# A change to a kernel

A Trainium2 kernel in raw Bass. Each change is traced through the code before it is run; then its result is given, and at the end why.

## The inputs

From the reference program:

~~~python
kernel_name = 'mk_gnn_ffn_d2_gnn_r8_5fb8da'
~~~

The reference program's inputs, by name, type and shape:

~~~text
x: float32 [6250, 256]
src: int32 [100000]
dst: int32 [100000]
L0_gnn_weight: float32 [256, 256]
L0_gnn_attn_l: float32 [4, 64]
L0_gnn_attn_r: float32 [4, 64]
L0_ffn_router_w1: float32 [256, 128]
L0_ffn_router_b1: float32 [128]
L0_ffn_router_w2: float32 [128, 6]
L0_ffn_router_b2: float32 [6]
L0_ffn_expert_w1: float32 [6, 256, 256]
L0_ffn_expert_b1: float32 [6, 256]
L0_ffn_expert_w2: float32 [6, 256, 256]
L0_ffn_expert_b2: float32 [6, 256]
L0_ffn_expert_w3: float32 [6, 256, 256]
L0_ffn_expert_b3: float32 [6, 256]
L1_gnn_W: float32 [256, 256]
L1_gnn_att_src: float32 [4, 64]
L1_gnn_att_dst: float32 [4, 64]
L1_gnn_bias: float32 [256]
L1_ffn_Wg: float32 [256, 8]
L1_ffn_bg: float32 [8]
L1_ffn_W1: float32 [8, 256, 1024]
L1_ffn_b1: float32 [8, 1024]
L1_ffn_W2: float32 [8, 1024, 256]
L1_ffn_b2: float32 [8, 256]
~~~

## The kernel

This version passes the check below. Parts that the changes do not touch are left out, as marked.

~~~python
import concourse.bass as bass
from concourse import mybir
from contextlib import ExitStack
F32 = mybir.dt.float32
I32 = mybir.dt.int32
F32R = mybir.dt.float32r
BF16 = mybir.dt.bfloat16
ALU = mybir.AluOpType
ACT = mybir.ActivationFunctionType
AX = mybir.AxisListType
P = 128
NODES, DIM = 6250, 256
EDGES = 100000
HEADS, CH = 4, 64
TILES = -(-NODES // P)
TAIL = NODES - (TILES - 1) * P
BODY = 7
TRIPS = TILES // BODY
assert TRIPS * BODY == TILES
KC = DIM // P
EPS = 1e-5
MT = 256
# ... lines 23 to 26 left out
NODEROWS = TILES * P
MAXT = -(-NODES // MT)
CAP = (MAXT + 1) * MT
NT = (2 * NODES) // MT + E1 + 2
# ... lines 31 to 34 left out
OFFS = (0, 6 * P, 12 * P)
# ... lines 36 to 49 left out
def freed(eng, sem, n):
    eng.wait_ge(sem, n + 1)
class Chain:
    def __init__(self, eng, sem, base=0):
        self.eng, self.sem, self.base, self.n = eng, sem, base, 0
    def mark(self, ins):
        self.n += 1
        ins.then_inc(self.sem, 1)
    def settle(self):
        self.eng.wait_ge(self.sem, self.base + self.n)
    def link(self, ins):
        self.mark(ins)
        self.settle()
def gnn_moe(nc, out, x, src, dst, L0_gnn_weight, L0_gnn_attn_l, L0_gnn_attn_r, L0_ffn_router_w1, L0_ffn_router_b1, L0_ffn_router_w2, L0_ffn_router_b2, L0_ffn_expert_w1, L0_ffn_expert_b1, L0_ffn_expert_w2, L0_ffn_expert_b2, L0_ffn_expert_w3, L0_ffn_expert_b3, L1_gnn_W, L1_gnn_att_src, L1_gnn_att_dst, L1_gnn_bias, L1_ffn_Wg, L1_ffn_bg, L1_ffn_W1, L1_ffn_b1, L1_ffn_W2, L1_ffn_b2, upto=99):
    with ExitStack() as whole:
        K = Shared()
        K.nc = nc
# ... lines 67 to 72 left out
            def sem(name, indirect=False):
                if indirect:
                    return whole.enter_context(nc.semaphore(f"{tag}_{name}"))
                used.append(stack.enter_context(nc.semaphore(f"{tag}_{name}")))
                return used[-1]
# ... lines 78 to 85 left out
        K.tools = tools
        sb, pb, sem = tools(whole, "g")
        def dram(name, shape, dt=F32):
            return nc.dram_tensor(name, shape, dt, kind="Internal").ap()
        K.T0 = dram("xt_ar", [TILES * P, DIM + 4])
        K.AL = dram("al", [TILES * P, 4])
        K.T1 = dram("h_as", [TILES * P, DIM + 4])
        K.XS = dram("slot_rows", [DUMP + 2 * P, WIDE])
        K.YS = dram("expert_out", [YDUMP + (max(E0, E1) + 1) * MT, DIM])
        K.SRCP = dram("src_padded", [EDGES + SE], I32)
        K.DSTP = dram("dst_padded", [EDGES + SE])
        K.GR = dram("granule_range", [2, NGRAN])
        K.RT = dram("tile_range", [TILES, 2])
        K.X = sb("x", [P, TILES, DIM])
        K.ident = sb("ident", [P, P])
        K.iota = sb("iota", [P, 512])
        K.pid = sb("pid", [P, 1])
        K.valid = sb("valid", [P, 1])
        K.valids = sb("valids", [P, TILES, 1])
        K.dump = sb("dump", [P, TILES, 2])
        K.vneg = sb("vneg", [P, 1])
        K.eps = sb("eps", [P, 1])
        K.tri = sb("tri", [P, P], BF16)
        K.ones = sb("ones", [P, P], BF16)
        K.onesf = sb("onesf", [P, max(TILES, NT)])
        K.POS = sb("slot_of", [P, TILES, 2], I32)
        K.WT = sb("weight_of", [P, TILES, 2])
        K.TE = sb("slot_tiles", [P, NT, 6], I32)
        K.PADS = sb("pads", [P, E1], I32)
        K.LAST = sb("last_pair", [P, 1], I32)
        K.ET = sb("edge_steps", [1, TILES, 3], I32)
        K.AD = sb("as_ad", [P, TILES, 8])
        K.dstI = sb("dst_first", [P, TILES], I32)
        K.srcI = sb("src_first", [P, TILES], I32)
# ... lines 120 to 135 left out
def setup(K, x, src, dst):
    nc = K.nc
    with ExitStack() as stack:
        sb, pb, sem = K.tools(stack, "s")
# ... lines 140 to 151 left out
        with nc.Block() as block:
            @block.gpsimd
            def _(gp):
# ... lines 155 to 157 left out
                nc.gpsimd.memset(K.ident[:, :], 0.0).then_inc(made, 1)
                nc.gpsimd.memset(K.ones[:, :], 1.0).then_inc(made, 1)
# ... lines 160 to 206 left out
            def _(act):
                act.dma_start(K.SRCP[0:EDGES].rearrange("(p e) -> p e", p=EROWS),
                              src.rearrange("(p e) -> p e", p=EROWS)).then_inc(stored, 16)
# ... lines 210 to 212 left out
                for k in range(2):
                    a = k * NODEROWS + NODES
                    act.dma_start(K.YS[a:(k + 1) * NODEROWS, :], zero[0:NODEROWS - NODES, :]).then_inc(stored, 16)
# ... lines 216 to 221 left out
def edge_ranges(K):
    nc = K.nc
    with ExitStack() as stack:
        sb, pb, sem = K.tools(stack, "er")
# ... lines 226 to 229 left out
        last = sb("last", [TILES, 1])
# ... lines 231 to 240 left out
        with nc.Block() as block:
# ... lines 242 to 255 left out
            def _(v):
                ch = Chain(v, step)
# ... lines 258 to 260 left out
                ch.link(nc.vector.tensor_scalar(last[:, :], first[:, :], float(P - 1), None, ALU.add))
                ch.link(nc.vector.tensor_scalar(hi[:, :], hi[:, :], first[:, 0:1], None, ALU.is_ge))
                ch.link(nc.vector.scalar_tensor_tensor(hi[:, :], lo[:, :], last[:, 0:1], hi[:, :], ALU.is_le, ALU.mult))
# ... lines 264 to 273 left out
                assert ch.n == 13
# ... lines 275 to 279 left out
def project(K, tag, pre, gat_weights=None, router=None, gate=None):
    nc = K.nc
    with ExitStack() as stack:
        sb, pb, sem = K.tools(stack, tag)
        routed = not gat_weights
        NC = DIM + 8 if gat_weights else (E0 if router else E1)
        stats = sb("stats", [P, BODY, 6])
        mv = sb("mv", [P, BODY, 2])
        std = sb("std", [P, BODY, 1])
        rstd = sb("rstd", [P, BODY, 1])
        yg = sb("yg", [P, BODY, DIM])
        yT = sb("yT", [P, BODY, KC, P])
        og = sb("og", [P, BODY, NC])
        w = sb("w", [P, KC, R0 if router else NC])
        if gat_weights:
            att = sb("att", [P, 2, DIM])
            prod = sb("prod", [P, 2, DIM])
        else:
            bias = sb("bias", [P, NC])
            E = NC
            Y = sb("Y", [P, TILES, WIDE])
            token = sb("token", [P, TILES])
            lg = sb("lg", [P, BODY, E])
# ... lines 303 to 308 left out
            Mb = sb("Mb", [P, BODY, E], BF16)
            before = sb("before", [P, E], BF16)
# ... lines 311 to 313 left out
            pr = pb("pr", [P, 512])
        if router:
            w2 = sb("w2", [P, NC])
            rb1 = sb("rb1", [P, 1])
            rhT = sb("rhT", [P, BODY, P])
            pR = [pb(f"pR{n}", [P, 512]) for n in range(2)]
        if pre == "attn0":
            rows = sb("rows", [P, BODY, DIM + 4])
            left = sb("left", [P, BODY, 4])
# ... lines 323 to 326 left out
        if pre == "combine":
            rows = sb("rows", [P, 2, BODY, DIM])
        pT = [pb(f"pT{n}", [P, 512]) for n in range(2)]
        pO = [pb(f"pO{n}", [P, 512]) for n in range(2)]
        w_in = sem("w_in")
        w_ready = sem("w_ready")
# ... lines 333 to 338 stand in the diff
        stats_ready = sem("stats_ready")
        std_ready = sem("std_ready")
        y_ready = sem("y_ready")
        y_kept = sem("y_kept")
        pT_ready = sem("pT_ready")
        yT_ready = sem("yT_ready")
        pR_ready = sem("pR_ready")
        rh_ready = sem("rh_ready")
        pO_ready = sem("pO_ready")
        o_ready = sem("o_ready")
# ... lines 349 to 355 left out
        masks = sem("masks")
        ranks = sem("ranks")
        slots_ready = sem("slots_ready")
        moved = sem("moved")
        sent = [sem(f"sent{k}", indirect=True) for k in range(2)] if routed else None
        count_in = sem("count_in")
        lifts = (rows_used, o_ready, pT_ready, y_kept, pO_ready, yT_ready, rh_ready, og_free)
        if routed:
# ... lines 364 to 376 left out
        def tables(ch):
            V = nc.vector
            v = ch.eng
            WT = K.WT
            v.sem_inc(count_in, 1)
            V.tensor_tensor(WT[:, :, 1:2], WT[:, :, 1:2], WT[:, :, 0:1], ALU.subtract).then_inc(exp_in, 1)
            ch.mark(V.tensor_scalar(kt[:, :], K.iota[:, 0:MAXT], float(MT), None, ALU.mult))
            ch.mark(V.tensor_scalar(tj[:, :], K.iota[:, 0:NT], float(MT), None, ALU.mult))
            v.wait_ge(ranks, TRIPS + 1)
            ch.link(V.tensor_copy(cnt[:, :], pr[:, 0:E]))
            ch.mark(V.tensor_tensor(K.PADS[:, 0:E], cnt[:, :], region[:, :], ALU.add))
            ch.link(V.tensor_tensor(cmp[:, :, :], cnt[:, :].rearrange("p (e o) -> p e o", o=1).to_broadcast([P, E, MAXT]),
                                    kt[:, :].rearrange("p (o k) -> p o k", o=1).to_broadcast([P, E, MAXT]), ALU.is_gt))
            ch.link(V.tensor_reduce(nt[:, :].rearrange("p (e o) -> p e o", o=1), cmp[:, :, :], AX.X, ALU.add))
            ch.mark(V.tensor_scalar(skip[:, :], nt[:, :], -float(MT), float(CAP), ALU.mult, ALU.add))
            ch.link(V.tensor_tensor_scan(end[:, :], K.onesf[:, 0:E], nt[:, :], 0.0, ALU.mult, ALU.add))
            ch.mark(V.tensor_scalar(c2[:, 1:NT], K.iota[:, 1:NT], 2.0, end[:, E - 1:E], ALU.mult, ALU.is_lt))
            ch.mark(V.tensor_scalar(ended[:, :], end[:, :], end[:, E - 1:E], None, ALU.is_lt))
            ch.link(V.tensor_tensor(cj[:, :, :], end[:, :].rearrange("p (o e) -> p o e", o=1).to_broadcast([P, NT, E]),
                                    K.iota[:, 0:NT].rearrange("p (j o) -> p j o", o=1).to_broadcast([P, NT, E]), ALU.is_le))
            ch.mark(V.tensor_reduce(half[:, :], c2[:, 1:NT], AX.X, ALU.add))
            ch.mark(V.tensor_reduce(final[:, :], ended[:, :], AX.X, ALU.add))
            ch.link(V.tensor_reduce(te[:, :, 0:1], cj[:, :, :], AX.X, ALU.add))
            ch.mark(V.tensor_copy(K.LAST[:, :], half[:, :]))
            ch.link(V.tensor_tensor(cj[:, :, :], cj[:, :, :], skip[:, :].rearrange("p (o e) -> p o e", o=1).to_broadcast([P, NT, E]), ALU.mult))
            ch.mark(V.tensor_scalar(te[:, :, 0], te[:, :, 0], final[:, 0:1], None, ALU.min))
            ch.link(V.tensor_reduce(te[:, :, 1:2], cj[:, :, :], AX.X, ALU.add))
            ch.link(V.tensor_tensor(te[:, :, 1], te[:, :, 1], tj[:, :], ALU.add))
            ch.mark(V.tensor_scalar(te[:, :, 1], te[:, :, 1], float(E * CAP), None, ALU.min))
            for n, at in ((2, 2), (1, 4)):
                ch.mark(V.memset(te[:, 0:n, at:at + 1], 1.0))
                ch.mark(V.tensor_tensor(te[:, n:NT, at], te[:, n:NT, 0], te[:, 0:NT - n, 0], ALU.not_equal))
            ch.settle()
            for at, less in ((2, -1.0), (4, 0.0)):
                ch.mark(V.tensor_tensor_scan(te[:, :, at + 1], K.onesf[:, 0:NT], te[:, :, at], less, ALU.mult, ALU.add))
            ch.settle()
            ch.mark(V.tensor_copy(K.TE[:, :, :], te[:, :, :]))
            v.wait_ge(exp_out, TRIPS + 1 if router else 1)
            ch.link(V.tensor_scalar(WT[:, :, 0:1], WT[:, :, 1:2], 1.0, None, ALU.add))
            ch.link(V.reciprocal(WT[:, :, 0:1], WT[:, :, 0:1]))
            ch.mark(V.tensor_tensor(WT[:, :, 1:2], WT[:, :, 1:2], WT[:, :, 0:1], ALU.mult))
# ... lines 418 to 429 stand in the diff
            @block.sync
            def _(sp):
                if gat_weights:
                    wd, first, second = gat_weights
                    for k in range(KC):
                        sp.dma_start(w[:, k, 0:DIM], wd[k * P:(k + 1) * P, :]).then_inc(w_in, 16)
                    for n, a in enumerate((first, second)):
                        sp.dma_start(att[:, n, :], a.rearrange("h c -> (h c)").partition_broadcast(P)).then_inc(w_in, 16)
                elif router:
                    r1, b1, r2, b2 = router
                    sp.dma_start(w[:, :, :], r1.rearrange("(k p) n -> p k n", p=P)).then_inc(w_in, 16)
                    sp.dma_start(rb1[:, :], b1.rearrange("(p o) -> p o", o=1)).then_inc(w_in, 16)
                    sp.dma_start(w2[:, :], r2).then_inc(w_in, 16)
                    sp.dma_start(bias[:, :], b2.partition_broadcast(P)).then_inc(w_in, 16)
                else:
                    wg, bg = gate
                    sp.dma_start(w[:, :, :], wg.rearrange("(k p) n -> p k n", p=P)).then_inc(w_in, 16)
                    sp.dma_start(bias[:, :], bg.partition_broadcast(P)).then_inc(w_in, 16)
# ... lines 448 to 458 stand in the diff
                            sp.dma_start(K.T0[bass.ds(r0, BODY * P), :].rearrange("(t p) c -> p t c", p=P),
                                         og[:, :, 0:DIM + 4]).then_inc(stored, 16)
                            sp.dma_start(K.AL[bass.ds(r0, BODY * P), :].rearrange("(t p) c -> p t c", p=P),
                                         og[:, :, DIM + 4:DIM + 8]).then_inc(stored, 16)
                        else:
                            sp.dma_start(K.T1[bass.ds(r0, BODY * P), :].rearrange("(t p) c -> p t c", p=P),
# ... lines 465 to 468 left out
            def _(gp):
                lift(gp, lifts)
                if routed:
                    nc.gpsimd.iota(token[:, :], pattern=[[P, TILES]], base=0, channel_multiplier=1,
                                   allow_small_or_imprecise_dtypes=True).then_inc(token_made, 1)
                def gather(i):
                    for j in range(BODY):
                        t = i * BODY + j
                        freed(gp, rows_used, max(0, t - BODY + 1))
                        gp.indirect_dma_start(rows[:, j, :], None, K.T0,
                                              bass.IndirectOffsetOnAxis(ap=K.dstI[:, t:t + 1], axis=0)).then_inc(gathered[j], 16)
                        gp.indirect_dma_start(left[:, j, :], None, K.AL,
                                              bass.IndirectOffsetOnAxis(ap=K.srcI[:, t:t + 1], axis=0)).then_inc(gathered[j], 16)
                def scatter(i, k):
                    gp.wait_ge(slots_ready, i + 1)
                    freed(gp, y_kept, (i + 1) * BODY)
                    if k == 1:
                        gp.wait_ge(moved, i + 1)
# ... lines 487 to 494 stand in the diff
                        scatter(i - late, 0)
                    if routed and 0 <= i - late - 1 < TRIPS:
                        scatter(i - late - 1, 1)
                if routed:
                    for k in range(2):
                        gp.wait_ge(sent[k], 16 * TILES)
            @block.vector
            def _(v):
                if gat_weights:
                    ch = Chain(v, w_ready)
                    v.wait_ge(w_in, 16 * n_w)
                    for k in range(KC):
                        ch.link(nc.vector.tensor_tensor(prod[:, :, :], att[:, :, :],
                                                        w[:, k:k + 1, 0:DIM].to_broadcast([P, 2, DIM]), ALU.mult))
                        ch.link(nc.vector.tensor_reduce(w[:, k, DIM:DIM + 8],
                                                        prod[:, :, :].rearrange("p n (h c) -> p (n h) c", h=HEADS),
                                                        AX.X, ALU.add))
                if routed:
                    v.wait_ge(token_made, 1)
                    nc.vector.tensor_copy(Y[:, :, DIM], token[:, :]).then_inc(consts, 1)
                    nc.vector.tensor_scalar(rev[:, :], K.iota[:, 0:E], -1.0, float(E), ALU.mult, ALU.add).then_inc(consts, 1)
# ... lines 516 to 523 stand in the diff
                            v.wait_ge(gathered[j], i * 32 + 32)
                        ch.link(nc.vector.tensor_tensor(z[:, :, :], left[:, :, :], rows[:, :, DIM:DIM + 4], ALU.add))
                        ch.link(nc.vector.scalar_tensor_tensor(z[:, :, :], z[:, :, :], 0.01, z[:, :, :], ALU.mult, ALU.max))
                        ch.link(nc.vector.tensor_reduce(z1[:, :, :], z[:, :, :], AX.X, ALU.max))
                        nc.vector.tensor_tensor(z[:, :, :], z[:, :, :], z1[:, :, :].to_broadcast([P, BODY, 4]),
                                                ALU.subtract).then_inc(z_ready, 1)
                        v.wait_ge(exps_done, i + 1)
                        ch.link(nc.vector.tensor_reduce(z1[:, :, :], z[:, :, :], AX.X, ALU.add))
                        ch.link(nc.vector.reciprocal(z1[:, :, :], z1[:, :, :]))
                        ch.link(nc.vector.tensor_tensor(z[:, :, :], z[:, :, :], z1[:, :, :].to_broadcast([P, BODY, 4]), ALU.mult))
                        for j in range(BODY):
                            ch.mark(nc.vector.tensor_tensor(
                                mix[:, j, :].rearrange("p (h c) -> p h c", h=HEADS),
                                rows[:, j, 0:DIM].rearrange("p (h c) -> p h c", h=HEADS),
                                z[:, j, :].rearrange("p (h o) -> p h o", o=1).to_broadcast([P, HEADS, CH]), ALU.mult))
# ... lines 539 to 544 left out
                        for j in range(BODY):
                            Xt = K.X[:, tiles(t0 + j, 1), :].rearrange("p o (h c) -> p (o h) c", h=HEADS)
                            nc.vector.tensor_tensor(Xt, Xt, tmp[:, j:j + 1, :].to_broadcast([P, HEADS, CH]),
# ... lines 548 to 550 left out
                    if pre == "combine":
                        v.wait_ge(rows_in, i * 32 + 32)
                        for j in range(BODY):
                            Xt = K.X[:, tiles(t0 + j, 1), :].rearrange("p o d -> p (o d)")
                            Wt = K.WT[:, tiles(t0 + j, 1), :].rearrange("p o d -> p (o d)")
                            ch.mark(nc.vector.scalar_tensor_tensor(Xt, rows[:, 0, j, :], Wt[:, 0:1], Xt, ALU.mult, ALU.add))
                        ch.settle()
                        for j in range(BODY):
                            Xt = K.X[:, tiles(t0 + j, 1), :].rearrange("p o d -> p (o d)")
                            Wt = K.WT[:, tiles(t0 + j, 1), :].rearrange("p o d -> p (o d)")
                            nc.vector.scalar_tensor_tensor(Xt, rows[:, 1, j, :], Wt[:, 1:2], Xt,
                                                           ALU.mult, ALU.add).then_inc(rows_used, 1)
                        freed(v, rows_used, i * BODY + BODY)
                        v.sem_inc(gate_sem, 1)
                    for j in range(BODY):
                        ch.mark(nc.vector.bn_stats(stats[:, j, :], K.X[:, tiles(t0 + j, 1), :].rearrange("p o d -> p (o d)")))
                    ch.settle()
                    v.sem_inc(gate_sem, 1)
# ... lines 569 to 593 stand in the diff
                    val = lg
                    if router:
                        ch.link(V.tensor_reduce(r[:, :, :], lg[:, :, :], AX.X, ALU.max))
                        V.tensor_tensor(p[:, :, :], lg[:, :, :], r[:, :, :].to_broadcast(te), ALU.subtract).then_inc(exp_in, 1)
                        v.wait_ge(exp_out, i + 1)
                        ch.link(V.tensor_reduce(r[:, :, :], p[:, :, :], AX.X, ALU.add))
                        ch.link(V.reciprocal(r[:, :, :], r[:, :, :]))
                        ch.link(V.tensor_tensor(p[:, :, :], p[:, :, :], r[:, :, :].to_broadcast(te), ALU.mult))
                        val = p
                    for k in range(2):
                        top = K.WT[:, tiles(t0, BODY), k:k + 1]
                        ch.link(V.tensor_reduce(top, val[:, :, :], AX.X, ALU.max))
                        ch.link(V.tensor_tensor(c[0][:, :, :], val[:, :, :], top.to_broadcast(te), ALU.is_equal))
                        ch.link(V.tensor_tensor(c[0][:, :, :], c[0][:, :, :], of_expert(rev), ALU.mult))
                        ch.link(V.tensor_reduce(r[:, :, :], c[0][:, :, :], AX.X, ALU.max))
                        ch.link(V.tensor_tensor(M[k][:, :, :], c[0][:, :, :], r[:, :, :].to_broadcast(te), ALU.is_equal))
                        if k == 0:
                            ch.link(V.scalar_tensor_tensor(val[:, :, :], M[0][:, :, :], -HUGE, val[:, :, :], ALU.mult, ALU.add))
                    for k in range(2):
                        ch.mark(V.tensor_tensor(M[k][:, :, :], M[k][:, :, :], K.valids[:, tiles(t0, BODY), :].to_broadcast(te), ALU.mult))
                    ch.settle()
                    V.tensor_tensor(Mb[:, :, :], M[0][:, :, :], M[1][:, :, :], ALU.add).then_inc(masks, 1)
                    v.wait_ge(ranks, i + 1)
                    ch.link(V.tensor_tensor(rank[:, :, :], pr[:, 0:BODY * E].rearrange("p (t e) -> p t e", e=E), of_expert(region), ALU.add))
                    ch.mark(V.tensor_reduce(here[:, :].rearrange("p (e o) -> p e o", o=1), Mb[:, :, :].rearrange("p t e -> p e t"), AX.X, ALU.add))
                    for k in range(2):
                        ch.mark(V.tensor_tensor(c[k][:, :, :], M[k][:, :, :], rank[:, :, :], ALU.mult))
                    ch.settle()
                    ch.mark(V.tensor_tensor(before[:, :], before[:, :], here[:, :], ALU.add))
                    for k in range(2):
# ... lines 624 to 651 stand in the diff
                            if j == 0:
                                freed(act, og_free, i)
                            if tag != "a0":
                                nc.scalar.activation(K.AD[:, bass.ds(t0 + j, 1), :].rearrange("p o d -> p (o d)"),
                                                     pO[j % 2][:, DIM:DIM + 8], ACT.Copy)
                            nc.scalar.activation(og[:, j, :], pO[j % 2][:, 0:NC], ACT.Copy).then_inc(o_ready, 1)
# ... lines 658 to 664 stand in the diff
                                             ACT.Copy).then_inc(yT_ready, 1)
                        if not gat_weights:
                            nc.scalar.activation(Y[:, bass.ds(t0 + j, 1), 0:DIM].rearrange("p o d -> p (o d)"), yg[:, j, :],
                                                 ACT.Copy).then_inc(y_kept, 1)
# ... lines 669 to 731 stand in the diff
def experts(K, tag, E, wa, ba, H, func, wm, bm, wl, bl):
    nc = K.nc
    HC = H // P
    units = HC + (H // P if wm is not None else 0)
    with ExitStack() as stack:
        sb, pb, sem = K.tools(stack, tag)
# ... lines 738 to 740 left out
        WA = [parts(f"WA{b}", [P, KC, H]) for b in range(2)]
        WL = [parts(f"WL{b}", [P, HC, DIM]) for b in range(2)]
        WM = [parts(f"WM{b}", [P, HC, H]) for b in range(2)] if wm is not None else None
        rawA = sb("rawA", [P, KC, H])
# ... lines 745 to 747 left out
        BA = sb("BA", [P, E * HC])
        BM = sb("BM", [P, E * HC]) if wm is not None else None
# ... lines 750 to 754 left out
        xT = parts("xT", [P, KC, MT])
# ... lines 756 to 759 left out
        pX = [pb(f"pX{b}", [P, KC, MT]) for b in range(2)]
        pH = [pb(f"pH{n}", [P, 512]) for n in range(4)]
        pO = [pb(f"pO{n}", [P, 512]) for n in range(2)]
# ... lines 763 to 783 left out
        o_ready = sem("o_ready")
# ... lines 785 to 787 left out
        lifts = (xT_ready, to_ready, pH_ready, h_ready, wa_split, wm_split, wl_split, o_ready, *pX_ready, *tile_done, *ob_free) + ((l_ready,) if parted else ())
        n_b = 2 if wm is not None else 1
        def field(eng, j, c, top):
            at = slice(j, j + 1) if isinstance(j, int) else bass.ds(j, 1)
            return eng.value_load(K.TE[0:1, at, c:c + 1].rearrange("o a b -> o (a b)"), min_val=0, max_val=top)
        def last_pair(eng):
            return eng.value_load(K.LAST[0:1, 0:1], min_val=0, max_val=(NT - 1) // 2 - 1)
        with nc.Block() as block:
            @block.gpsimd
            def _(gp):
# ... lines 798 to 800 left out
                def split_last(i, b):
                    before = field(gp, i * 2 + b, 3, NT)
# ... lines 803 to 810 left out
                    gp.wait_ge(wl_high, before + 1)
# ... lines 812 to 814 left out
                with gp.Fori(0, gp.snap(last_pair(gp) + 1)) as i:
                    for b in range(2):
                        freed(gp, o_ready, (i * 2 + b + 1) * SUB)
# ... lines 818 to 828 left out
            def _(sp):
# ... lines 830 to 836 left out
                def load(to, in_sem, src, row, rows):
                    sp.dma_start(to[:, :, :], src[bass.ds(row, rows), :].rearrange("(k p) h -> p k h", p=P)).then_inc(in_sem, 16)
                def rows(i, b):
# ... lines 840 to 843 left out
                    sp.dma_start(xs[b][:, :, :], K.XS[bass.ds(r0, MT), :].rearrange("(s p) d -> p s d", p=P)).then_inc(x_in[b], 16)
                def weights(i, b):
                    e = field(sp, i * 2 + b, 0, E - 1)
                    before = field(sp, i * 2 + b, 3, NT)
                    ra = sp.snap(e * DIM)
                    rl = sp.snap(e * H)
                    with sp.If(field(sp, i * 2 + b, 4, 1) > 0):
# ... lines 851 to 857 left out
                        sp.dma_start(rawB[:, :], bl_r[bass.ds(ra, DIM)].partition_broadcast(P)).then_inc(wl_in, 16)
                sp.wait_ge(pad_made, 2)
                for e in range(E):
                    r0 = sp.value_load(K.PADS[0:1, e:e + 1], min_val=0, max_val=BLANK - MT)
                    sp.dma_start(K.XS[bass.ds(r0, MT), :].rearrange("(s p) d -> p s d", p=P), pad[:, e % 2, :, :]).then_inc(padded, 16)
                sp.dma_start(K.XS[E * CAP:E * CAP + MT, :].rearrange("(s p) d -> p s d", p=P), pad[:, E % 2, :, :]).then_inc(padded, 16)
                sp.wait_ge(padded, 16 * (E + 1))
                last = last_pair(sp)
# ... lines 866 to 874 left out
            def _(pe):
                def transpose(i, b):
                    pe.wait_ge(x_in[b], i * 16 + 16)
                    if not isinstance(i, int):
                        freed(pe, xT_ready, i * 2 + b - 1)
                    for s in range(SUB):
                        for k in range(KC):
                            last = nc.tensor.transpose(pX[b][:, k, s * P:(s + 1) * P], xs[b][:, s, k * P:(k + 1) * P], K.ident[:, :])
                    last.then_inc(pX_ready[b], 1)
# ... lines 884 to 889 left out
                def hidden(i, b, W, src, nk, u0):
                    for u in range(HC):
                        if u0 + u - 3 > HC or not u0:
                            freed(pe, h_ready, (i * 2 + b) * units + max(0, u0 + u - 3))
                        for k in range(nk):
                            last = product(pH[(u0 + u) % 4][:, 0:MT], [w[:, k, u * P:(u + 1) * P] for w in W[b]],
                                           [a[:, k, :] for a in src], k == 0, k == nk - 1)
                        last.then_inc(pH_ready, 1)
# ... lines 898 to 908 left out
                def final(i, b):
# ... lines 910 to 912 left out
                    for s in range(SUB):
                        freed(pe, o_ready, (i * 2 + b) * SUB)
                        for k in range(HC):
                            last = product(pO[s][:, 0:DIM], [a[:, k, s * P:(s + 1) * P] for a in act_in[b]],
                                           [w[:, k, :] for w in WL[b]], k == 0, k == HC - 1)
                        last.then_inc(half_ready if s == 0 else tile_done[b], 1)
                pe.wait_ge(biases_in, 16 * n_b)
                last = last_pair(pe)
# ... lines 921 to 940 left out
            def _(act):
                act.wait_ge(biases_in, 16 * n_b)
                with act.Fori(0, act.snap(last_pair(act) + 1)) as i:
                    for b in range(2):
                        e = field(act, i * 2 + b, 0, E - 1)
                        freed(act, tile_done[b], i)
                        for u in range(units):
                            freed(act, pH_ready, (i * 2 + b) * units + u + 1)
                            dst, bias, c = (hT, BA, u) if u < HC else (mT, BM, u - HC)
                            at = bias[:, bass.ds(e * HC + c, 1)]
# ... lines 951 to 953 left out
                            nc.scalar.activation(dst[b][0][:, c, :], pH[u % 4][:, 0:MT], func, bias=at).then_inc(h_ready, 1)
            @block.vector
            def _(v):
# ... lines 957 to 966 left out
                def split_others(i, b, u, before):
# ... lines 968 to 973 left out
                    at = slice(u * size, (u + 1) * size)
                    V.tensor_copy(high[:, at], raw[:, at]).then_inc(wa_high, 1)
                    def rest():
                        v.wait_ge(wa_high, before * HC + (u + 1))
# ... lines 978 to 981 left out
                def low(i, b, following):
                    i2, b2 = (i, 1) if b == 0 else (i + 1, 0)
                    if following:
                        before = field(v, i2 * 2 + b2, 3, NT)
# ... lines 986 to 1010 left out
                def o_out(i, b):
# ... lines 1012 to 1014 left out
                    for s in range(SUB):
# ... lines 1016 to 1019 left out
                        V.tensor_tensor(ob[b][:, s, :], pO[s][:, 0:DIM], BL[b][:, :], ALU.add).then_inc(o_ready, 1)
                for e in range(2):
                    last = V.memset(pad[:, e, :, 0:DIM], 0.0)
                last.then_inc(pad_made, 1)
                last = last_pair(v)
# ... lines 1025 to 1043 left out
def attention(K, bias_in):
    nc = K.nc
    J = range(len(CHUNKS))
    with ExitStack() as stack:
        sb, pb, sem = K.tools(stack, "at")
# ... lines 1049 to 1056 left out
        with nc.Block() as block:
# ... lines 1058 to 1075 left out
            def _(gp):
                gp.wait_ge(gm_ready, 1)
                nc.gpsimd.partition_all_reduce(gt[:, :], gm[:, :], P, bass.bass_isa.ReduceOp.max).then_inc(gm_all, 1)
# ... lines 1079 to 1085 left out
        G = [sb(f"G{j}", [P, CHUNKS[j], DIM + 4]) for j in J]
        OH = [sb(f"OH{j}", [P, CHUNKS[j], P]) for j in J]
        OT = [sb(f"OT{j}", [P, CHUNKS[j], P]) for j in J]
# ... lines 1089 to 1094 left out
        bias = sb("bias", [P, DIM])
# ... lines 1096 to 1114 left out
        chain = sem("chain")
# ... lines 1116 to 1119 left out
        def tile_steps(eng, t):
            at = slice(t, t + 1) if isinstance(t, int) else bass.ds(t, 1)
# ... lines 1122 to 1124 left out
        with nc.Block() as block:
            @block.sync
            def _(sp):
                sp.dma_start(bias[:, :], bias_in.partition_broadcast(P)).then_inc(bias_ld, 16)
                with sp.Fori(0, TILES) as t:
# ... lines 1130 to 1133 left out
                    sp.dma_start(own[:, :], K.T1[bass.ds(r0, P), :]).then_inc(own_in, 16)
                    with sp.Fori(0, n) as g:
# ... lines 1136 to 1138 left out
                        at = [sp.snap(e0 + OFFS[j]) for j in J]
                        for j in J:
                            ne = CHUNKS[j] * P
                            freed(sp, scored[j], s)
                            sp.dma_start(idx[j][:, :], K.SRCP[bass.ds(at[j], ne)].rearrange("(p c) -> p c", p=P)).then_inc(src_in[j], 16)
                            freed(sp, onehots[j], s)
                            sp.dma_start(dcol[j][:, :], K.DSTP[bass.ds(at[j], ne)].rearrange("(p c) -> p c", p=P)).then_inc(dst_in[j], 16)
                            sp.dma_start(drow[j][:, :], K.DSTP[bass.ds(at[j], ne)].partition_broadcast(P)).then_inc(dst_in[j], 16)
            @block.gpsimd
            def _(gp):
                lift(gp, lifts)
                n, s0 = tile_steps(gp, TILES - 1)
                with gp.Fori(0, gp.snap(s0 + n)) as s:
                    for j in J:
# ... lines 1153 to 1155 left out
                        for c in range(CHUNKS[j]):
                            gp.indirect_dma_start(G[j][:, c, :], None, K.T1,
                                                  bass.IndirectOffsetOnAxis(ap=idx[j][:, c:c + 1], axis=0)).then_inc(gathered[j], 16)
            @block.vector
            def _(v):
# ... lines 1161 to 1178 left out
                def weigh(s, j):
                    c = CHUNKS[j]
                    v.wait_ge(ex_ready, s * NJ + j + 1)
                    rows = G[j][:, :, 0:DIM].rearrange("p c (h k) -> p c h k", h=HEADS)
                    ex = G[j][:, :, DIM:DIM + 4].rearrange("p c (h o) -> p c h o", o=1).to_broadcast([P, c, HEADS, CH])
                    V.tensor_tensor(rows, rows, ex, ALU.mult).then_inc(msg_ready, 1)
# ... lines 1185 to 1208 left out
                def tile(t, before):
# ... lines 1210 to 1213 left out
                    V.tensor_copy(cur[:, :], adm[:, bass.ds(t, 1), :].rearrange("p o k -> p (o k)")).then_inc(cur_ready, 1)
# ... lines 1215 to 1221 left out
                    V.tensor_tensor(ACC[:, 0:DIM].rearrange("p (h k) -> p h k", h=HEADS),
                                    own[:, 0:DIM].rearrange("p (h k) -> p h k", h=HEADS),
                                    ex_t.rearrange("p (h o) -> p h o", o=1).to_broadcast([P, HEADS, CH]), ALU.mult).then_inc(own_used, 1)
# ... lines 1225 to 1256 left out
            def _(pe):
                def destinations(s, j):
                    freed(pe, onehots[j], s + 1)
                    freed(pe, scored[j], s)
                    for c in range(CHUNKS[j]):
                        last = nc.tensor.matmul(pAd[j][:, 8 * c:8 * c + 8], OT[j][:, c, :], cur[:, :], start=True, stop=True)
                    last.then_inc(ad_ready, 1)
                def aggregate(s, j):
                    pe.wait_ge(msg_ready, s * NJ + j + 1)
                    for c in range(CHUNKS[j]):
                        last = nc.tensor.matmul(pAgg[:, 0:DIM + 4], OH[j][:, c, :], G[j][:, c, :],
                                                start=(j == 0 and c == 0), stop=(j == NJ - 1 and c == CHUNKS[j] - 1))
                    last.then_inc(agg_done[j], 1)
# ... lines 1270 to 1282 left out
def finish(K, out, combine):
    nc = K.nc
    with ExitStack() as stack:
        sb, pb, sem = K.tools(stack, "f")
        rows = [sb(f"rows{k}", [P, BODY, DIM]) for k in range(4)]
        rows_in = [sem(f"rows_in{b}") for b in range(2)]
# ... lines 1289 to 1291 left out
        with nc.Block() as block:
            @block.scalar
            def _(act):
                for i in range(TRIPS if combine else 0):
# ... lines 1296 to 1298 left out
                    for k in range(2):
                        a = k * NODEROWS + i * BODY * P
                        act.dma_start(rows[2 * b + k][:, :, :],
                                      K.YS[a:a + BODY * P, :].rearrange("(t p) d -> p t d", p=P)).then_inc(rows_in[b], 16)
            @block.vector
            def _(v):
                for i in range(TRIPS if combine else 0):
                    b = i % 2
                    v.wait_ge(rows_in[b], 32 * (i // 2 + 1))
# ... lines 1308 to 1315 left out
            def _(sp):
# ... lines 1317 to 1322 left out
                sp.wait_ge(stored, 16 * (TRIPS + 1))
# ... lines 1324 to 1342 left out
~~~

## The check

Each version is built for the chip and then run in the instruction-level simulator with its race detector on. The run must end, and the outputs must be finite and agree with the reference within bounds. A version can fail by a data race, a semaphore race, a deadlock, NaN or inf, wrong values, a read of memory that it has not written, or a refusal by the build. The simulator fills memory that was never written with NaN and refuses most reads of bytes that still belong to an earlier tile. The race detector takes semaphore waits and drains, with what follows from them, as order. Queue order serves between TensorE's matmuls and transposes, except in the row-tile case below; on another engine it does not order a compute instruction's write after an earlier compute instruction's read, whatever the distance. It also counts as data races, when nothing orders them, two engines on one PSUM bank and 32-partition quadrant, reads included; two matmuls from different row tiles of one tiling mode into one bank and quadrant; and two Pool instructions in which different Q7 cores both read or both write the same 16 partitions, the cores being counted from each operand's start partition. A wait on an engine's compute instruction covers its earlier compute instructions. Most reads of SBUF or PSUM bytes last written under another tensor's name are refused, padding included.

## Change 1, to the kernel above

~~~diff
--- before.py
+++ after.py
@@ -333,6 +333,8 @@
         gathered = [sem(f"gathered{j}", indirect=True) for j in range(BODY)] if pre == "attn0" else None
         rows_in = sem("rows_in")
         rows_used = sem("rows_used")
+        rstd_ready = sem("rstd_ready")
+        place_chain = sem("place_chain")
         chain = sem("chain")
         exps_done = sem("exps_done")
         z_ready = sem("z_ready")
@@ -418,12 +420,11 @@
         n_w = 4 if gat_weights else (4 if router else 2)
         n_tables = (3 if tag == "a0" else 1) if gat_weights else 0
         def load_results(sp, i):
-            at = [sp.snap(i * (BODY * P) + k * NODEROWS) for k in range(2)] if not isinstance(i, int) else [k * NODEROWS for k in range(2)]
             freed(sp, rows_used, i * BODY)
             for k in range(2):
-                a = at[k] if not isinstance(i, int) else at[k]
-                src = K.YS[bass.ds(a, BODY * P), :] if not isinstance(i, int) else K.YS[a:a + BODY * P, :]
-                sp.dma_start(rows[:, k, :, :], src.rearrange("(t p) d -> p t d", p=P)).then_inc(rows_in, 16)
+                a = i * (BODY * P) + k * NODEROWS
+                at = slice(a, a + BODY * P) if isinstance(i, int) else bass.ds(sp.snap(a), BODY * P)
+                sp.dma_start(rows[:, k, :, :], K.YS[at, :].rearrange("(t p) d -> p t d", p=P)).then_inc(rows_in, 16)
         def tiles(t, n):
             return slice(t, t + n) if isinstance(t, int) else bass.ds(t, n)
         with nc.Block() as block:
@@ -448,11 +449,12 @@
                 if gat_weights:
                     if pre == "combine":
                         load_results(sp, 0)
+                        load_results(sp, 1)
                     with sp.Fori(0, TRIPS) as i:
                         r0 = sp.snap(i * (BODY * P))
                         if pre == "combine":
-                            with sp.If(i < TRIPS - 1):
-                                load_results(sp, i + 1)
+                            with sp.If(i < TRIPS - 2):
+                                load_results(sp, i + 2)
                         n_st = sp.snap((i + 1) * (32 if tag == "a0" else 16))
                         freed(sp, o_ready, i * BODY + BODY)
                         if tag == "a0":
@@ -487,8 +489,8 @@
                     for t in range(i * BODY, (i + 1) * BODY):
                         gp.indirect_dma_start(K.XS, bass.IndirectOffsetOnAxis(ap=K.POS[:, t, k:k + 1], axis=0),
                                               Y[:, t, :], None).then_inc(sent[k], 16)
-                late = 1 if pre == "attn0" else 0
-                for i in range(TRIPS + 2):
+                late = 2 if pre == "attn0" else 0
+                for i in range(TRIPS + late + 1):
                     if pre == "attn0" and i < TRIPS:
                         gather(i)
                     if routed and 0 <= i - late < TRIPS:
@@ -516,8 +518,9 @@
                     nc.vector.tensor_scalar(region[:, :], K.iota[:, 0:E], float(CAP), None, ALU.mult).then_inc(consts, 1)
                     nc.vector.memset(before[:, :], 0.0).then_inc(consts, 1)
                     v.wait_ge(consts, 4)
-                def trip(i, per):
+                def update(i):
                     t0 = i * BODY
+                    per = {None: 0, "attn0": 6 + 2 * BODY, "combine": BODY}[pre] + BODY
                     ch = Chain(v, chain, i * per)
                     if pre == "attn0":
                         for j in range(BODY):
@@ -569,25 +572,27 @@
                     for j in range(BODY):
                         last = nc.vector.bn_aggr(mv[:, j, :], stats[:, j, :])
                     last.then_inc(stats_ready, 1)
+                    assert ch.n == per
+                def norm(i):
+                    t0 = i * BODY
                     v.wait_ge(std_ready, i + 1)
-                    ch.link(nc.vector.reciprocal(rstd[:, :, :], std[:, :, :]))
+                    nc.vector.reciprocal(rstd[:, :, :], std[:, :, :]).then_inc(rstd_ready, 1)
+                    v.wait_ge(rstd_ready, i + 1)
                     freed(v, pT_ready, i * BODY)
-                    if not gat_weights:
+                    if routed:
                         freed(v, y_kept, i * BODY)
                     for j in range(BODY):
                         nc.vector.tensor_scalar(yg[:, j, :], K.X[:, tiles(t0 + j, 1), :].rearrange("p o d -> p (o d)"),
                                                 mv[:, j, 0:1], rstd[:, j, :], ALU.subtract, ALU.mult).then_inc(y_ready, 1)
-                    if not gat_weights:
-                        for j in range(BODY):
-                            freed(v, pO_ready, i * BODY + j + 1)
-                            nc.vector.tensor_tensor(lg[:, j, :],
-                                                    pO[j % 2][:, 0:NC], bias[:, :], ALU.add).then_inc(o_ready, 1)
-                    if routed:
-                        freed(v, o_ready, (i + 1) * BODY)
-                        place(ch, i, t0)
-                    return ch.n
-                def place(ch, i, t0):
+                placing = 21 + (4 if router else 0)
+                def place(i):
                     V = nc.vector
+                    t0 = i * BODY
+                    ch = Chain(v, place_chain, i * placing)
+                    freed(v, pO_ready, i + 1)
+                    V.tensor_tensor(lg[:, :, :], pO[0][:, 0:BODY * E].rearrange("p (t e) -> p t e", e=E),
+                                    bias[:, :].rearrange("p (o e) -> p o e", o=1).to_broadcast([P, BODY, E]), ALU.add).then_inc(o_ready, 1)
+                    freed(v, o_ready, i + 1)
                     te = [P, BODY, E]
                     def of_expert(ap):
                         return ap[:, :].rearrange("p (o e) -> p o e", o=1).to_broadcast(te)
@@ -624,28 +629,44 @@
                         ch.mark(V.tensor_reduce(pos[:, :, k:k + 1], c[k][:, :, :], AX.X, ALU.add))
                     ch.settle()
                     ch.link(V.tensor_tensor(pos[:, :, :], pos[:, :, :], K.dump[:, tiles(t0, BODY), :], ALU.add))
-                    if not isinstance(i, int):
+                    assert ch.n == placing, ch.n
+                    if not isinstance(i, int) or i > 0:
                         move(i - 1, t0 - BODY)
                     V.tensor_copy(K.POS[:, tiles(t0, BODY), :], pos[:, :, :]).then_inc(slots_ready, 1)
                 def move(i, t0):
                     v.wait_ge(sent[0], i * (16 * BODY) + 16 * BODY)
                     nc.vector.tensor_scalar(Y[:, tiles(t0, BODY), DIM:DIM + 1].rearrange("p t o -> p (t o)"), token[:, tiles(t0, BODY)],
                                             float(NODEROWS), None, ALU.add).then_inc(moved, 1)
-                per = trip(0, 0)
-                with v.Fori(1, TRIPS) as i:
-                    assert trip(i, per) == per
+                def trip(i):
+                    if not isinstance(i, int) or i + 1 < TRIPS:
+                        norm(i + 1)
+                    if routed:
+                        place(i)
+                    if not isinstance(i, int) or i + 2 < TRIPS:
+                        update(i + 2)
+                update(0)
+                norm(0)
+                update(1)
+                trip(0)
+                with v.Fori(1, TRIPS - 2) as i:
+                    trip(i)
+                trip(TRIPS - 2)
+                trip(TRIPS - 1)
                 if routed:
                     move(TRIPS - 1, (TRIPS - 1) * BODY)
-                    tables(Chain(v, chain, TRIPS * per))
+                    tables(Chain(v, place_chain, TRIPS * placing))
             @block.scalar
             def _(act):
-                with act.Fori(0, TRIPS) as i:
-                    t0 = i * BODY
+                def deviations(i):
                     if pre == "attn0":
                         act.wait_ge(z_ready, i + 1)
                         nc.scalar.activation(z[:, :, :], z[:, :, :], ACT.Exp).then_inc(exps_done, 1)
                     act.wait_ge(stats_ready, i + 1)
                     nc.scalar.activation(std[:, :, :], mv[:, :, 1:2], ACT.Sqrt, bias=K.eps[:, 0:1]).then_inc(std_ready, 1)
+                deviations(0)
+                deviations(1)
+                with act.Fori(0, TRIPS) as i:
+                    t0 = i * BODY
                     def take(j):
                         if gat_weights:
                             freed(act, pO_ready, i * BODY + j + 1)
@@ -658,7 +679,7 @@
                     def hidden(j):
                         act.wait_ge(pR_ready, i * BODY + j + 1)
                         nc.scalar.activation(rhT[:, j, :], pR[j % 2][:, 0:P], ACT.Relu, bias=rb1[:, 0:1]).then_inc(rh_ready, 1)
-                    freed(act, pO_ready, i * BODY)
+                    freed(act, pO_ready, i if routed else i * BODY)
                     for j in range(BODY):
                         freed(act, pT_ready, i * BODY + j + 1)
                         nc.scalar.activation(yT[:, j, :, :].rearrange("p k m -> p (k m)"), pT[j % 2][:, 0:KC * P],
@@ -669,63 +690,78 @@
                         if router:
                             if j:
                                 hidden(j - 1)
-                        elif j:
+                        elif j and gat_weights:
                             take(j - 1)
                     if router:
                         hidden(BODY - 1)
                         act.wait_ge(exp_in, i + 1)
                         nc.scalar.activation(p[:, :, :], p[:, :, :], ACT.Exp).then_inc(exp_out, 1)
-                    else:
+                    elif gat_weights:
                         take(BODY - 1)
+                    with act.If(i < TRIPS - 2):
+                        deviations(i + 2)
                 if routed:
                     act.wait_ge(exp_in, TRIPS + 1 if router else 1)
                     nc.scalar.activation(K.WT[:, :, 1:2], K.WT[:, :, 1:2], ACT.Exp).then_inc(exp_out, 1)
             @block.tensor
             def _(pe):
-                with pe.Fori(0, TRIPS) as i:
-                    def transpose(j):
-                        pe.wait_ge(y_ready, i * BODY + j + 1)
-                        freed(pe, yT_ready, i * BODY + max(0, j - 1))
+                def transpose(i, j):
+                    pe.wait_ge(y_ready, i * BODY + j + 1)
+                    freed(pe, yT_ready, i * BODY + max(0, j - 1))
+                    for k in range(KC):
+                        last = nc.tensor.transpose(pT[j % 2][:, k * P:(k + 1) * P], yg[:, j, k * P:(k + 1) * P], K.ident[:, :])
+                    last.then_inc(pT_ready, 1)
+                def outputs(i, j, left, right, n):
+                    if gat_weights:
+                        freed(pe, o_ready, i * BODY + max(0, j - 1))
+                    elif j == 0:
+                        freed(pe, o_ready, i)
+                    out = pO[j % 2][:, 0:NC] if gat_weights else pO[0][:, j * NC:(j + 1) * NC]
+                    for k in range(n):
+                        last = nc.tensor.matmul(out, left(k), right(k), start=(k == 0), stop=(k == n - 1))
+                    if gat_weights or j == BODY - 1:
+                        last.then_inc(pO_ready, 1)
+                def multiply(i, j):
+                    freed(pe, yT_ready, i * BODY + j + 1)
+                    if router:
+                        freed(pe, rh_ready, i * BODY + max(0, j - 1))
                         for k in range(KC):
-                            last = nc.tensor.transpose(pT[j % 2][:, k * P:(k + 1) * P], yg[:, j, k * P:(k + 1) * P], K.ident[:, :])
-                        last.then_inc(pT_ready, 1)
-                    def multiply(j):
-                        freed(pe, yT_ready, i * BODY + j + 1)
-                        if router:
-                            freed(pe, rh_ready, i * BODY + max(0, j - 1))
-                            for k in range(KC):
-                                last = nc.tensor.matmul(pR[j % 2][:, 0:P], w[:, k, :], yT[:, j, k, :], start=(k == 0), stop=(k == KC - 1))
-                            last.then_inc(pR_ready, 1)
-                        else:
-                            freed(pe, o_ready, i * BODY + max(0, j - 1))
-                            for k in range(KC):
-                                last = nc.tensor.matmul(pO[j % 2][:, 0:NC], yT[:, j, k, :], w[:, k, :], start=(k == 0), stop=(k == KC - 1))
-                            last.then_inc(pO_ready, 1)
-                    def second(j):
-                        freed(pe, rh_ready, i * BODY + j + 1)
-                        freed(pe, o_ready, i * BODY + max(0, j - 1))
-                        nc.tensor.matmul(pO[j % 2][:, 0:NC], rhT[:, j, :], w2[:, :], start=True, stop=True).then_inc(pO_ready, 1)
-                    if gat_weights:
-                        pe.wait_ge(w_ready, 2 * KC)
+                            last = nc.tensor.matmul(pR[j % 2][:, 0:P], w[:, k, :], yT[:, j, k, :], start=(k == 0), stop=(k == KC - 1))
+                        last.then_inc(pR_ready, 1)
                     else:
-                        pe.wait_ge(w_in, 16 * n_w)
+                        outputs(i, j, lambda k: yT[:, j, k, :], lambda k: w[:, k, :], KC)
+                def second(i, j):
+                    freed(pe, rh_ready, i * BODY + j + 1)
+                    outputs(i, j, lambda k: rhT[:, j, :], lambda k: w2[:, :], 1)
+                def count(i):
+                    pe.wait_ge(masks, i + 1)
+                    nc.tensor.matmul(pr[:, 0:BODY * E], K.tri[:, :], Mb[:, :, :].rearrange("p t e -> p (t e)"), start=True, stop=False)
+                    for j in range(BODY - 1):
+                        n = BODY - 1 - j
+                        nc.tensor.matmul(pr[:, (j + 1) * E:BODY * E].rearrange("p (t e) -> p t e", e=E), K.ones[:, :],
+                                         Mb[:, j:j + 1, :].to_broadcast([P, n, E]), start=False, stop=False)
+                    nc.tensor.matmul(pr[:, 0:BODY * E].rearrange("p (t e) -> p t e", e=E), K.ones[:, :],
+                                     before[:, :].rearrange("p (o e) -> p o e", o=1).to_broadcast([P, BODY, E]),
+                                     start=False, stop=True).then_inc(ranks, 1)
+                def trip(i):
                     for j in range(BODY + 2):
                         if j < BODY:
-                            transpose(j)
+                            transpose(i, j)
                         if 1 <= j <= BODY:
-                            multiply(j - 1)
+                            multiply(i, j - 1)
                         if router and j >= 2:
-                            second(j - 2)
-                    if routed:
-                        pe.wait_ge(masks, i + 1)
-                        nc.tensor.matmul(pr[:, 0:BODY * E], K.tri[:, :], Mb[:, :, :].rearrange("p t e -> p (t e)"), start=True, stop=False)
-                        for j in range(BODY - 1):
-                            n = BODY - 1 - j
-                            nc.tensor.matmul(pr[:, (j + 1) * E:BODY * E].rearrange("p (t e) -> p t e", e=E), K.ones[:, :],
-                                             Mb[:, j:j + 1, :].to_broadcast([P, n, E]), start=False, stop=False)
-                        nc.tensor.matmul(pr[:, 0:BODY * E].rearrange("p (t e) -> p t e", e=E), K.ones[:, :],
-                                         before[:, :].rearrange("p (o e) -> p o e", o=1).to_broadcast([P, BODY, E]),
-                                         start=False, stop=True).then_inc(ranks, 1)
+                            second(i, j - 2)
+                        if routed and j == 2 and not isinstance(i, int):
+                            count(i - 1)
+                if gat_weights:
+                    pe.wait_ge(w_ready, 2 * KC)
+                else:
+                    pe.wait_ge(w_in, 16 * n_w)
+                trip(0)
+                with pe.Fori(1, TRIPS) as i:
+                    trip(i)
+                if routed:
+                    count(TRIPS - 1)
                 if routed:
                     pe.wait_ge(count_in, 1)
                     nc.tensor.matmul(pr[:, 0:E], K.ones[:, :], before[:, :], start=True, stop=True).then_inc(ranks, 1)
~~~

### Trace

1. Hunks in order.
 - Semaphores `rstd_ready` and `place_chain` are added.
 - `load_results` is rewritten with the same addresses: `rows`, `K.YS`, `rows_in`.
 - SP preloads trips 0 and 1, then `i + 2` under `If(i < TRIPS - 2)`.
 - Pool's `late` becomes 2 for "attn0", with range `TRIPS + late + 1`.
 - Vector's `trip(i, per)` splits into `update`, `norm` and `place`; `lg` is formed in one add from `pO[0]`.
 - Vector's order becomes update(0), norm(0), update(1), then trip(i) = norm(i+1), place(i), update(i+2).
 - ScalarE's Exp/Sqrt move into `deviations`: 0 and 1 before the loop, `i + 2` at the end of each body.
 - `take` is kept for `gat_weights` only.
 - TensorE packs routed outputs into `pO[0]` with one `pO_ready` a trip; `count(i - 1)` runs inside trip i at j == 2.

2. Constants. TILES = 49, BODY = 7, TRIPS = 7. `freed(eng, sem, n)` waits for n + 1, and semaphores in `lifts` start one up: `rows_used, o_ready, pT_ready, y_kept, pO_ready, yT_ready, rh_ready, og_free`. `stats_ready`, `std_ready`, `ranks` and `masks` are not in that printed tuple.

3. SP preload. Does a second load into the single `rows` buffer overwrite live rows? load_results(1) waits rows_used >= 8, that is, all seven second adds of update(0). At i = 0, load_results(2) waits >= 15, update(1). update(1) follows norm(0) and waits `rows_in` for load 1, which SP has already issued, so SP reaches its store. For middle i = 3, load 5 waits for update(4), issued in Vector's trip(2) after norm(3). That needs the trip-2 transposes, hence ScalarE's trip 2 and og_free from store 1, which SP issued earlier. At i = 5 and 6 the If is false; the last load is trip 6, at i = 4. No cycle for the combining projection.

4. Pool. At i = 2 it gathers trip 2 (t = 14 waits rows_used past 8, update(1)), then scatters trip 0. For range(10), the last scatter(6, 1) comes at i = 9. With `late` 0 the range is 8 and scatter(6, 1) comes at i = 7. Counts match `16 * TILES`.

5. Single buffers under the new Vector order. Can update(1) overwrite `mv` while norm(0) reads it? Its bn_aggr follows `ch.settle()` on later bn_stats marks, and a wait on those covers norm(0)'s instructions. `stats` is safe because norm(0) waited `std_ready` 1, which follows bn_aggr through `stats_ready`. `std` is rewritten by deviations(1) only after stats_ready 2, issued behind norm(0)'s reciprocal. `rstd` in norm(1) is written after std_ready 2, reached through update(1)'s bn_aggr, later than norm(0)'s reads. These close.

6. Chain counts. In `place`, without the router: 5 + 1 + 5 links for the picks (11), 2 masked (13), rank (14), here (15), two c (17), before (18), two pos (20), last link (21). The router adds 4. This equals `placing = 21 + (4 if router else 0)`. In `update`, "combine" gives 7 + 7. The "attn0" count has marks in left-out lines, guarded by `assert ch.n == per`.

7. PSUM packing. Seven products of NC columns go into `pO[0]`, each group opening with `start=True`. The Trainium skill's PSUM page says a first matmul clears the written bits of the whole bank, not its data. The groups are issued one after another and each finishes before the next begins: KC products for the gate, one for the router. Earlier columns therefore keep their sums. Vector reads after the one `pO_ready`, and the next trip's first product waits `o_ready`.

8. Cross-engine waits of a routed projection, first trip. Prologue: Vector runs update(0), norm(0), update(1); ScalarE runs deviations(0) and (1), giving stats_ready = 2 and std_ready = 2. ScalarE's loop body i = 0 makes seven `yT_ready` increments, bringing it to 1 + 7 = 8, with the seven Y copies; for the router it also does `hidden` and waits exp_in 1.
 Vector's trip(0): norm(1) waits pT_ready and y_kept, both met by trip 0, and writes `yg`. place(0) then takes pO_ready 2, signals exp_in if routing, and increments `masks` to 1. Next comes `v.wait_ge(ranks, i + 1)`: ranks >= 1.

9. Who supplies ranks 1? Is it count(0) on TensorE at the end of trip 0? No: `if routed and j == 2 and not isinstance(i, int): count(i - 1)` skips the static trip(0), so count(0) is inside trip(1), after that trip's earlier instructions. TensorE trip(1): j = 0 transposes, with y_ready met by norm(1). j = 1 transposes, then runs multiply(1, 0), which begins `freed(pe, yT_ready, i * BODY + j + 1)` = freed 8, so yT_ready >= 9. It stands at 8. The ninth increment is ScalarE's copy for trip 1, j = 0.

10. Does ScalarE reach trip 1? The end of its body 0 has `with act.If(i < TRIPS - 2): deviations(i + 2)`; 0 < 5 holds, so deviations(2) is entered. For "attn0" it first waits z_ready >= 3, otherwise stats_ready >= 3. Both come only from Vector's update(2).

11. Does Vector reach update(2)? `trip` calls norm(1), place(0), then update(2). place(0) is stopped at ranks >= 1. Hence Vector waits for TensorE's count(0); TensorE stops before it for ScalarE's yT copy for trip 1, j = 0; ScalarE stops before that for Vector's update(2). Could another increment break the ring? `ranks` is printed with increments only in `count` and the later table matmul, `yT_ready` only in ScalarE's loop beyond its lift, and `stats_ready` only in bn_aggr. Each engine's stream is in order, so the ring is closed and independent of timing. It arises for both the router and the gate.

12. GAT projections have no `place` and no `count`; deviations(i+2) then needs only norm(i+1), which needs trip i's transposes, already served. They proceed, so the first GAT projection gives no earlier stop in the printed lines.

13. Weighing. The buffer checks in steps 3 to 7 show no race or bad value ahead of the hang. The three-engine ring of steps 8 to 11 is certain at trip 0 of the first routed projection. The forecast is that the run stops there with Vector, TensorE and ScalarE waiting on each other.

Verdict before the run: it deadlocks (chance of passing: 3 in 100).

### Result

The version deadlocked.

~~~text
DeadlockException: Deadlock detected!
simulate(): machine quiescent with 17 timeline(s) still parked — deadlock:
  core 0 I-1693: parked on SemWait { wait: SyncWait { sync_type: semaphore, id: 175, ant_name: Some("a1_ranks"), wait_mode: sem_ge_imm, wait_value: Some(1), wait_reg: None }, receive_overhead_ns: 7 }
  core 0 I-2423: parked on SemWait { wait: SyncWait { sync_type: semaphore, id: 156, ant_name: Some("a1_z_ready"), wait_mode: sem_ge_reg, wait_value: None, wait_reg: Some("Activation_tmp_2420") }, receive_overhead_ns: 8 }
[cut]
~~~

## Trying a fix

Step 11's ring: the message parks `a1_ranks` at >= 1 and ScalarE on `a1_z_ready`, the step 10 wait; the rest is cut. `count(i - 1)` must precede every wait for trip i's `yT_ready`, so j == 0 suits it and keeps the deferred count and early `deviations`.

~~~diff
--- before.py
+++ after.py
@@ -752,5 +752,5 @@
                         if router and j >= 2:
                             second(i, j - 2)
-                        if routed and j == 2 and not isinstance(i, int):
+                        if routed and j == 0 and not isinstance(i, int):
                             count(i - 1)
                 if gat_weights:
~~~

Before count(0), trip(1) now waits only for y_ready from norm(1), yT_ready >= 8 from ScalarE's body 0, and masks 1 from place(0). All precede deviations(2), so ranks 1 releases update(2). Later trips repeat this, Pool's scatters included. No count or buffer changes, and `pr`, `Mb` and `before` keep their semaphore order. The remaining risk is a race in the reordered Vector stream or left-out lines that the deadlock hid. Chance of passing: 84 in 100.

The patched version passed the check.

The pass confirms that issuing `count(i - 1)` at `j == 0` cures the ring; the patched version was not run on a chip. It gives up an overlap: `transpose(i, 1)`, `transpose(i, 2)`, `multiply(i, 0)`, `multiply(i, 1)` and the router's `second(i, 0)` now queue behind `masks`. "must precede every wait" is too strong: calling `deviations` later, inside the next ScalarE body after its `j` = 1 copy and, for the router, after the `hidden(0)` that follows it and feeds `second(i, 0)`, would also open the ring.

## Why change 1 failed

The rule is the code's waits, plus the Trainium skill's architecture page: each engine has its own instruction stream and synchronises only through semaphores. Before the change, TensorE issued a trip's count at the end of that same trip, ahead of every wait of the next, and ScalarE took its statistics wait at the start of a body, after `ranks` could be served. A chip would hang too (not run).

The trace in hindsight. The forecast was right, and by the right cause: steps 8 to 11 decided it. The recounts hold: `placing` 21 or 25, `late` 2 giving range(10).

Step 12 is false in "needs only norm(i+1)": `update(i+2)` with "combine" also waits `rows_in` for load i + 2. SP issues that load before its `o_ready` wait, so the conclusion stands.

Step 3's store ordering (`og_free`) and step 6's "attn0" count rest partly on left-out lines. The result settles the hang; the buffer checks of steps 5 and 7 are supported by the patched version's pass in the simulator only.

To carry over. When software pipelining moves one engine's work a trip later and another's prefetch a trip earlier, write each engine's new issue order for the first trip and for a middle one, and follow every wait to its producer and to the waits in front of that producer. A producer may stand behind a wait on another engine, but no such chain may come back to an instruction that is issued behind the wait it started from.
